# A change to a kernel

A Trainium2 kernel in Tile for eight cores. Each change is traced through the code before it is run; then its result is given, and at the end why.

## The inputs

From the reference program:

~~~python
kernel_name = 'mk_vit_tower_d1_tok_img768_r4_1c338b'
~~~

The reference program's inputs, by name, type and shape, before any split over the cores:

~~~text
x: bfloat16 [32, 3, 96, 96]
L0_tok_ln1_w: bfloat16 [768]
L0_tok_ln1_b: bfloat16 [768]
L0_tok_W: bfloat16 [768, 192]
L0_tok_b: bfloat16 [192]
L0_tok_ln2_w: bfloat16 [192]
L0_tok_ln2_b: bfloat16 [192]
L0_tok_cls: bfloat16 [1, 192]
L0_tok_pos: bfloat16 [37, 192]
L0_attn_A_re: bfloat16 [192, 64]
L0_attn_A_im: bfloat16 [192, 64]
L0_attn_B_mat: bfloat16 [192, 64]
L0_attn_C_mat: bfloat16 [192, 64]
L0_attn_delta: bfloat16 [192]
L0_ffn_gate_weight: bfloat16 [16, 192]
L0_ffn_Wg: bfloat16 [16, 768, 192]
L0_ffn_Wu: bfloat16 [16, 768, 192]
L0_ffn_Wd: bfloat16 [16, 192, 768]
L0_ffn_Ws_g: bfloat16 [384, 192]
L0_ffn_Ws_u: bfloat16 [384, 192]
L0_ffn_Ws_d: bfloat16 [192, 384]
~~~

## The kernel

This version passes the check below.

~~~python
import contextlib
import ml_dtypes
import numpy as np
from concourse import bass, mybir
BF = mybir.dt.bfloat16
FP = mybir.dt.float32
ALU = mybir.AluOpType
AF = mybir.ActivationFunctionType
ALL = [list(range(8))]
P = 128
D = 192
H = 96
ROWS = 74
TOK = 148
NT = 8 * TOK
CAP = 148
NF = 37
EPS = 1e-5
def input_shard_spec():
    ax = ("core_a", "core_b", "hbm")
    return {
        "x": (ax, None, None, None),
        "L0_attn_A_re": (ax, None),
        "L0_attn_A_im": (ax, None),
        "L0_attn_B_mat": (ax, None),
        "L0_attn_C_mat": (ax, None),
        "L0_attn_delta": (ax,),
        "L0_ffn_Wg": (ax, None, None),
        "L0_ffn_Wu": (ax, None, None),
        "L0_ffn_Wd": (ax, None, None),
    }
class Packed:
    def __init__(self):
        self.parts, self.at, self.n = [], {}, 0
    def add(self, name, a):
        a = np.asarray(a, np.float32)
        rows = a.shape[0]
        flat = a.reshape(rows, -1)
        full = np.zeros((P, flat.shape[1]), np.float32)
        full[:rows] = flat
        if full.shape[1] % 2:
            full = np.concatenate([full, np.zeros((P, 1), np.float32)], 1)
        self.at[name] = (rows, self.n, flat.shape[1])
        self.parts.append(full)
        self.n += full.shape[1]
    def array(self, dtype):
        return np.ascontiguousarray(np.concatenate(self.parts, 1).astype(dtype))
def build_constants():
    early, dft, late, fp, pick = Packed(), Packed(), Packed(), Packed(), Packed()
    early.add("ident", np.eye(P))
    half = np.zeros((P, 4))
    half[:64, 0] = half[64:, 1] = 1
    half[:64, 2] = half[64:, 3] = -1
    early.add("half", half)
    f = np.arange(NF)
    L = 2 * NF - 1
    fwd = np.zeros((ROWS, 2, 111))
    inv = np.zeros((111, 2, ROWS))
    fk3 = np.zeros((126, 3, 111))
    w = np.where(f == 0, 1.0, 2.0) / L
    for t in range(NF):
        ang = 2 * np.pi * ((f * t) % L) / L
        cos, sin = np.cos(ang), np.sin(ang)
        for e in range(2):
            r = e * NF + t
            fwd[r, e] = np.concatenate([cos - sin, -sin, cos])
            inv[:, e, r] = np.concatenate([w * (cos - sin), -w * cos, -w * sin])
        for i in range(3):
            fk3[i * 42 + t, i] = np.concatenate([cos, cos - sin, -sin - cos])
    dft.add("fwd", fwd)
    dft.add("inv", inv)
    dft.add("fk3", fk3)
    rep = np.arange(P) % 64
    ex = np.arange(P) // 64
    step = [2.0 / 64 ** (k + 1) for k in range(3)]
    late.add("blk", (ex[:, None] == ex[None, :]).astype(np.float32))
    late.add("tri", np.triu(np.ones((P, P)), 1))
    late.add("iota", np.tile(np.arange(1, CAP + 1), (P, 1)))
    late.add("emask", np.stack([np.stack([(ex == 0) * s, (ex == 1) * s], 1) for s in step], 1))
    e2 = np.zeros((98, 2))
    e2[96, 0] = e2[97, 1] = 1
    late.add("e2", e2)
    slot = np.full((P, 3), -7.0)
    slot[:, 0] = slot[:, 1] = np.arange(1, P + 1)
    for p in range(64):
        if p % 32 < CAP - P:
            slot[p, 2] = P + 1 + p % 32
    fp.add("slot", slot)
    sel = np.zeros((P, 144))
    sel[np.arange(P), 64 + np.arange(P) % 16] = 1
    late.add("sel", sel)
    hs = np.zeros((ROWS, 2, 2, 80))
    for tok in range(TOK):
        hs[tok % ROWS, tok // ROWS, tok % 2, 16 * (tok % 10 // 2) + tok // 10] = 1
    late.add("hs", hs)
    pick.add("erow", np.stack([ex == 0, ex == 0, ex == 1, ex == 1]))
    mult = np.concatenate([np.arange(6), 6 * np.arange(7)])
    fp.add("odd", -(np.arange(32) % 2.0)[:, None])
    fp.add("mult", np.tile(mult, (P, 1)))
    reset = np.ones((4, 10))
    reset[:, 0] = 0
    fp.add("reset", np.tile(reset.reshape(1, -1), (P, 1)))
    fp.add("thr0", (-1 + rep * step[0])[:, None])
    for k in range(2):
        fp.add("c%d" % k, (rep * step[k + 1] - step[k] - rep * step[k])[:, None])
    return early, dft, late, fp, pick, step
EARLY, DFT, LATE, FPC, PICK, STEP = build_constants()
def kernel(tc, ins, outs):
    nc = tc.nc
    ET = mybir.EngineType
    ins = {k: v[tuple(slice(None) for _ in v.shape)] for k, v in ins.items()}
    out = outs[0][:, :, :]
    V, S, G, T, SP = nc.vector, nc.scalar, nc.gpsimd, nc.tensor, nc.sync
    early_d = nc.inline_tensor(EARLY.array(ml_dtypes.bfloat16), name="c_early")
    dft_d = nc.inline_tensor(DFT.array(ml_dtypes.bfloat16), name="c_dft")
    late_d = nc.inline_tensor(LATE.array(ml_dtypes.bfloat16), name="c_late")
    fp_d = nc.inline_tensor(FPC.array(np.float32), name="c_fp")
    pick_d = nc.inline_tensor(PICK.array(ml_dtypes.bfloat16)[0:4], name="c_pick")
    XW = D + 2
    x2_pad = nc.dram_tensor("x2_all", [8, 160, D], BF)[:, :, :]
    x2_all = x2_pad[:, 0:TOK, :].rearrange("r (j p) f -> r j p f", j=2)
    sc_pad = nc.dram_tensor("sc_all", [8, 160, 32], BF)[:, :, :]
    sc_all = sc_pad[:, 0:TOK, :].rearrange("r (j p) f -> r j p f", j=2)
    q_d = nc.dram_tensor("q_d", [20, P], BF)[:, :]
    gpid = G.partition_id()
    with tc.sbuf_pool(name="sb", bufs=1) as sb, contextlib.ExitStack() as stack, \
            tc.manual_schedule(engines={ET.PE, ET.Activation, ET.DVE, ET.SP, ET.Pool}):
        def st(name, shape, dt=FP):
            return sb.tile(shape, dt, name=name)
        def const(tile, packed, name):
            rows, at, n = packed.at[name]
            return tile[0:rows, at:at + n]
        S.preload_act_table_set("silu_and_others")
        X = [st("X%d" % j, [36, 16, 6, 16], BF) for j in range(2)]
        def load_x(j):
            SP.dma_start(out=X[j][:].rearrange("p a b c -> p (a b c)"), in_=ins["x"][2 * j:2 * j + 2].rearrange("b c (nh ph) w -> (b c nh) (ph w)", ph=16))
        def load_abcd(eng, k):
            eng.dma_start(out=abcd[:, k, :], in_=ins[names[k]].rearrange("(i a) n -> i (a n)", a=2))
        load_x(0)
        ce = st("ce", [P, EARLY.n], BF)
        SP.dma_start(out=ce[:], in_=early_d[:, :])
        load_x(1)
        abcd = st("abcd", [12, 4, P], BF)
        names = ["L0_attn_A_re", "L0_attn_A_im", "L0_attn_B_mat", "L0_attn_C_mat"]
        dl = st("dl", [12, 2], BF)
        W = st("W", [P, 2, 3, D], BF)
        wb = st("wb", [P, 2, 2, 3], BF)
        cf = st("cf", [P, FPC.n], FP)
        b0 = st("b0", [1, D], BF)
        SP.dma_start(out=dl[:], in_=ins["L0_attn_delta"].rearrange("(i a) -> i a", a=2))
        load_abcd(SP, 0)
        SP.dma_start(out=W[:].rearrange("p h c d -> p h (c d)"), in_=ins["L0_tok_W"].rearrange("(h p c) d -> p h (c d)", h=2, c=3))
        G.dma_start(out=cf[:], in_=fp_d[:, :])
        for k in (1, 2, 3):
            load_abcd(G, k)
        for k, nm in ((0, "w"), (1, "b")):
            G.dma_start(out=wb[:, k], in_=ins["L0_tok_ln1_" + nm].rearrange("(h p c) -> p h c", h=2, c=3))
        G.dma_start(out=b0[:], in_=ins["L0_tok_b"].unsqueeze(0))
        w2 = st("w2", [ROWS, D], BF)
        b2 = st("b2", [ROWS, D], BF)
        pos = st("pos", [ROWS, D], BF)
        SP.dma_start(out=w2[:], in_=ins["L0_tok_ln2_w"].unsqueeze(0).broadcast_to([ROWS, D]))
        SP.dma_start(out=pos[:], in_=ins["L0_tok_pos"].unsqueeze(0).broadcast_to([2, NF, D]))
        for e in range(2):
            SP.dma_start(out=b2[e * NF + 1:(e + 1) * NF, :], in_=ins["L0_tok_ln2_b"].unsqueeze(0).broadcast_to([NF - 1, D]))
        SP.dma_start(out=b2[0:NF + 1:NF, :], in_=ins["L0_tok_cls"].broadcast_to([2, D]))
        Wsg = st("Wsg", [P, 3, D], BF)
        Wsu = st("Wsu", [P, 3, D], BF)
        Wsd = st("Wsd", [96, 2, 384], BF)
        Wg = st("Wg", [P, 2, 6, D], BF)
        Wu = st("Wu", [P, 2, 6, D], BF)
        Wd = st("Wd", [96, 2, 2, 768], BF)
        cd = st("cd", [P, DFT.n], BF)
        SP.dma_start(out=cd[:], in_=dft_d[:, :])
        gw = st("gw", [16, D], BF)
        SP.dma_start(out=gw[:], in_=ins["L0_ffn_gate_weight"])
        SP.dma_start(out=Wg[:].rearrange("p e i d -> p e (i d)"), in_=ins["L0_ffn_Wg"].rearrange("e (p i) d -> p e (i d)", i=6))
        SP.dma_start(out=Wu[:].rearrange("p e i d -> p e (i d)"), in_=ins["L0_ffn_Wu"].rearrange("e (p i) d -> p e (i d)", i=6))
        SP.dma_start(out=Wsu[:], in_=ins["L0_ffn_Ws_u"].rearrange("(p i) d -> p i d", i=3))
        SP.dma_start(out=Wsg[:], in_=ins["L0_ffn_Ws_g"].rearrange("(p i) d -> p i d", i=3))
        cl = st("cl", [P, LATE.n], BF)
        cp = st("cp", [4, PICK.n], BF)
        SP.dma_start(out=cl[:], in_=late_d[:, :])
        SP.dma_start(out=cp[:], in_=pick_d[:, :])
        ident = const(ce, EARLY, "ident")
        half = const(ce, EARLY, "half")
        fwd = const(cd, DFT, "fwd").rearrange("p (e f) -> p e f", e=2)
        inv = const(cd, DFT, "inv").rearrange("p (e r) -> p e r", e=2)
        fk3 = const(cd, DFT, "fk3").rearrange("p (i f) -> p i f", i=3)
        low = st("low", [96, D + 32], BF)
        G.memset(low[:], -3.0)
        wsrc = st("wsrc", [P, 512], BF)
        V.memset(wsrc[:], 1.0)
        onesb = wsrc[:, 0:P]
        XT = [[st("XT%d%d" % (j, c), [P, ROWS, 2], BF) for c in range(3)] for j in range(2)]
        for j in range(2):
            for c in range(3):
                V.memset(XT[j][c][:, 0:ROWS:NF, :], 0.0)
        rows = st("rows", [33, TOK], BF)
        V.memset(rows[:], 0.0)
        epsc = st("epsc", [P, 2])
        V.memset(epsc[:, 0:1], EPS)
        V.memset(epsc[:, 1:2], EPS * EPS)
        wbl = st("wbl", [P, 6, 33], BF)
        V.memset(wbl[:], 0.0)
        e32 = st("e32", [1, 33], BF)
        V.memset(e32[:], 0.0)
        V.memset(e32[:, 32:33], 1.0)
        qb = st("qb", [P, P], BF)
        G.memset(qb[:], 0.0)
        zrow = st("zrow", [1, 2 * D], BF)
        V.memset(zrow[:], 0.0)
        x2 = st("x2", [ROWS, 2, D], BF)
        scr = st("scr", [ROWS, 2, 32], BF)
        xsc = st("xsc", [P, 10, 32], BF)
        xall = st("xall", [P, 10, XW], BF)
        ohT = st("ohT", [P, 3, 1280], BF)
        orow = st("orow", [P, 3, D], BF)
        def warm(n, cols=512):
            for _ in range(n):
                T.matmul(pfil[:, 0:cols], lhsT=onesb, rhs=wsrc[:, 0:cols], start=True, stop=True)
        WgT = st("WgT", [96, 2, 2, 6, P], BF)
        WuT = st("WuT", [96, 2, 2, 6, P], BF)
        WdT = st("WdT", [P, 2, 6, D], BF)
        WsgT = st("WsgT", [96, 2, 3, P], BF)
        WsuT = st("WsuT", [96, 2, 3, P], BF)
        WsdT = st("WsdT", [P, 3, D], BF)
        ash = st("ash", [P, 3, 2, 5, 16], BF)
        sgs, ups = st("sgs", [P, 3, 160], BF), st("ups", [P, 3, 160], BF)
        h1 = st("h1", [ROWS, 2, D])
        h1s = st("h1s", [ROWS, 2, 2, D], BF)
        sent = st("sent", [32, TOK], BF)
        recv = st("recv", [4, 8, TOK], BF)
        pfp = stack.enter_context(tc.psum_pool(name="pfill", bufs=1))
        pfil = pfp.tile([P, 512], FP, name="pfil")
        hs = const(cl, LATE, "hs").rearrange("p (j o n) -> p j o n", j=2, o=2)
        def residual(o):
            for j in range(2):
                for k in range(2):
                    T.matmul(pfil[0:80, o * D:(o + 1) * D], lhsT=hs[:, j, o, :], rhs=h1s[:, j, k, :], start=False, stop=False)
        pa = stack.enter_context(tc.psum_pool(name="pa", bufs=3))
        def psa(name, dt=FP):
            return pa.tile([P, 512 if dt == FP else 1024], dt, name=name, tag="psa")
        with tc.psum_pool(name="p1", bufs=4) as pp:
            def ps(name, dt=FP):
                return pp.tile([P, 512 if dt == FP else 1024], dt, name=name, tag="ps")
            def flip_weight(which, e, h, copy=None, ps=psa):
                pt = ps("pt%s%d%d" % (which, e, h), BF)
                if which in "gu":
                    src, dst = (Wg, WgT) if which == "g" else (Wu, WuT)
                    for i in range(6):
                        T.transpose(out=pt[0:96, i * P:(i + 1) * P], in_=src[:, e, i, h * 96:(h + 1) * 96], identity=ident)
                    pair = dst[:, h, e], pt[0:96, 0:768].rearrange("p (i f) -> p i f", i=6)
                else:
                    for ii in range(3):
                        for hh in range(2):
                            T.transpose(out=pt[:, ii * D + hh * 96:ii * D + hh * 96 + 96], in_=Wd[:, e, hh, 3 * h + ii::6], identity=ident[0:96, 0:96])
                    pair = WdT[:, e, 3 * h:3 * h + 3, :], pt[:, 0:576].rearrange("p (i d) -> p i d", i=3)
                return copy(*pair) if copy else pair
            def flip_shared(src, dst, nm, copy=None, ps=psa):
                pt = ps("pt" + nm, BF)
                if nm == "sd":
                    for i in range(3):
                        for h in range(2):
                            T.transpose(out=pt[:, i * D + h * 96:i * D + h * 96 + 96], in_=Wsd[:, h, i::3], identity=ident[0:96, 0:96])
                    pair = WsdT[:], pt[:, 0:576].rearrange("p (i d) -> p i d", i=3)
                else:
                    for h in range(2):
                        for i in range(3):
                            T.transpose(out=pt[0:96, (h * 3 + i) * P:(h * 3 + i + 1) * P], in_=src[:, i, h * 96:(h + 1) * 96], identity=ident)
                    pair = dst[:], pt[0:96, 0:768].rearrange("p (h i f) -> p h i f", h=2, i=3)
                return copy(*pair) if copy else pair
            warm(5)
            tp = ps("tpABC", BF)
            pd = ps("pdel")
            prm = st("prm", [P, 5, 12])
            dlb = st("dlb", [12, 2, 64], BF)
            pxt0, XR = [], []
            for j in range(2):
                XR.append(st("XR%d" % j, [36, 6, 16, 16], BF))
            V.tensor_copy(XR[0][:], X[0][:].rearrange("p ph nw pw -> p nw ph pw"))
            V.tensor_copy(dlb[:], dl[:].unsqueeze(2).broadcast_to([12, 2, 64]))
            V.tensor_copy(XR[1][:], X[1][:].rearrange("p ph nw pw -> p nw ph pw"))
            def patches(j):
                pxt0.append(ps("pxt0%d" % j, BF))
                XRf = XR[j][:].rearrange("p nw ph pw -> p (nw ph pw)")
                for s in range(12):
                    T.transpose(out=pxt0[j][:, s * 36:(s + 1) * 36], in_=XRf[:, s * P:(s + 1) * P], identity=ident[0:36, 0:36])
            patches(0)
            T.matmul(pd[:, 0:12], lhsT=dlb[:].rearrange("p a n -> p (a n)"), rhs=ident[0:12, 0:12], start=True, stop=True)
            for k in (1, 0):
                T.transpose(out=tp[:, k * 12:(k + 1) * 12], in_=abcd[:, k, :], identity=ident[0:12, 0:12])
            warm(1, 128)
            patches(1)
            warm(1)
            def spread(copy, j, c):
                pv = pxt0[j][:, 0:432].rearrange("p (s b c n) -> p c b n s", s=12, b=2, c=3)
                copy(XT[j][c][:].rearrange("p (b t) h -> p b (t h)", b=2)[:, :, 2:74].rearrange("p b (n s) -> p b n s", n=6), pv[:, c])
            S.copy(prm[:, 4, :], pd[:, 0:12])
            S.copy(prm[:, 0:2, :], tp[:, 0:24].rearrange("p (k i) -> p k i", k=2))
            tp2 = ps("tpC", BF)
            for k in (2, 3):
                T.transpose(out=tp2[:, k * 12:(k + 1) * 12], in_=abcd[:, k, :], identity=ident[0:12, 0:12])
            for c in range(3):
                spread(S.copy, 1, c)
            mult = const(cf, FPC, "mult")
            dA = st("dA", [P, 2, 12])
            argr = st("argr", [P, 12, 13])
            ang = st("ang", [P, 2, 12, 13])
            angk = st("angk", [P, 2, 12, 13])
            w1f = st("w1f", [P, 6])
            Wp = st("Wp", [P, 6, D], BF)
            Wv = W[:].rearrange("p h c d -> p (h c) d")
            X2 = [[st("X2%d%d" % (j, c), [P, ROWS, 2], BF) for c in range(3)] for j in range(2)]
            def scale_w(k):
                V.tensor_scalar(Wp[:, k, :], Wv[:, k, :], w1f[:, k:k + 1], None, ALU.mult)
            mb = mult.unsqueeze(1).broadcast_to([P, 12, 13])
            V.scalar_tensor_tensor(dA[:, 1], prm[:, 1, :], float(1 / (2 * np.pi)), prm[:, 4, :], ALU.mult, ALU.mult)
            V.tensor_tensor(dA[:, 0], prm[:, 0, :], prm[:, 4, :], ALU.mult)
            V.tensor_tensor(ang[:, 0], dA[:, 1, :].unsqueeze(2).broadcast_to([P, 12, 13]), mb, ALU.mult)
            spread(V.tensor_copy, 0, 0)
            V.tensor_scalar(ang[:, 1], ang[:, 0], 0.25, None, ALU.add)
            spread(V.tensor_copy, 0, 1)
            V.tensor_scalar(angk[:], ang[:], 12582912.0, 12582912.0, ALU.add, ALU.subtract)
            spread(V.tensor_copy, 0, 2)
            V.tensor_tensor(ang[:], ang[:], angk[:], ALU.subtract)
            V.tensor_copy(w1f[:], wb[:, 0].rearrange("p h c -> p (h c)"))
            for k, to in ((0, 0), (1, 32)):
                V.tensor_copy(wbl[:, :, to], wb[:, k].rearrange("p h c -> p (h c)"))
            cw = st("cw", [P, 12, 12])
            a_re, a_im, b_m, c_m = (prm[:, k, :] for k in range(4))
            t = [cw[:, k, :] for k in range(12)]
            G.tensor_tensor(argr[:], dA[:, 0, :].unsqueeze(2).broadcast_to([P, 12, 13]), mb, ALU.mult)
            G.tensor_tensor(t[1], a_re, a_re, ALU.mult)
            G.tensor_tensor(t[2], a_im, a_im, ALU.mult)
            G.tensor_tensor(t[1], t[1], t[2], ALU.add)
            for c in range(3):
                S.activation(X2[1][c][:], XT[1][c][:], AF.Square)
            S.copy(prm[:, 2:4, :], tp2[:, 24:48].rearrange("p (k i) -> p k i", k=2))
            sc_ = st("sincos", [P, 2, 12, 13])
            S.activation(sc_[:], ang[:], AF.Sin, scale=6.283185)
            S.preload_act_table_set("natural_log_exp_and_others")
            for k in range(6):
                scale_w(k)
            V.reciprocal(t[1], t[1])
            for c in range(3):
                G.tensor_tensor(X2[0][c][:], XT[0][c][:], XT[0][c][:], ALU.mult)
            negmu = st("negmu", [1, TOK])
            musq = st("musq", [1, TOK])
            varr = st("varr", [1, TOK])
            lnv = st("lnv", [1, TOK])
            csb = st("csb", [33, D], BF)
            mag = st("mag", [P, 12, 13])
            pr1, pr2, pcb, pe = ps("pr1"), ps("pr2"), ps("pcb"), ps("pe")
            py = [ps("py0"), ps("py1")]
            def colsum(dst, j, src):
                for k in range(6):
                    T.matmul(dst[0:1, j * ROWS:(j + 1) * ROWS], lhsT=onesb[:, 0:1], rhs=src[j][k % 3][:, :, k // 3], start=k == 0, stop=k == 5)
            def embed(j):
                for k in range(6):
                    T.matmul(py[j][0:ROWS, 0:D], lhsT=XT[j][k % 3][:, :, k // 3], rhs=Wp[:, k, :], start=k == 0, stop=False)
            for j in (1, 0):
                colsum(pr1, j, XT)
            colsum(pr2, 1, X2)
            G.tensor_tensor(t[3], b_m, c_m, ALU.mult)
            G.tensor_tensor(t[3], t[3], t[1], ALU.mult)
            G.tensor_tensor(t[4], a_re, t[3], ALU.mult)
            G.tensor_tensor(t[5], a_im, t[3], ALU.mult)
            for k in range(6):
                T.matmul(pcb[0:33, 0:D], lhsT=wbl[:, k, :], rhs=Wv[:, k, :], start=k == 0, stop=False)
            T.matmul(pcb[0:33, 0:D], lhsT=e32[:], rhs=b0[:], start=False, stop=True)
            colsum(pr2, 0, X2)
            V.tensor_scalar(negmu[:], pr1[0:1, 0:TOK], -1.0 / 768, None, ALU.mult)
            V.tensor_tensor(musq[:], negmu[:], negmu[:], ALU.mult)
            V.tensor_copy(rows[0:1, :], negmu[:])
            S.activation(mag[:], argr[:], AF.Exp)
            zz = st("zz", [P, 2, 12, 13])
            V.tensor_tensor(zz[:], sc_[:], mag[:].unsqueeze(1).broadcast_to([P, 2, 12, 13]), ALU.mult)
            V.scalar_tensor_tensor(varr[:], pr2[0:1, 0:TOK], 1.0 / 768, musq[:], ALU.mult, ALU.subtract)
            for j in range(2):
                embed(j)
            S.copy(csb[:], pcb[0:33, 0:D])
            S.activation(lnv[:], varr[:], AF.Ln, bias=epsc[0:1, 0:1])
            rv4 = rows[32:33, :].rearrange("p (b t) -> p b t", b=4)[:, :, 1:NF]
            S.activation(rv4, lnv[:].rearrange("p (b t) -> p b t", b=4)[:, :, 1:NF], AF.Exp, scale=0.5)
            for j in range(2):
                T.matmul(pe[0:ROWS, j:j + 1], lhsT=varr[:, j * ROWS:(j + 1) * ROWS], rhs=epsc[0:1, 0:1], start=True, stop=True)
            for j in range(2):
                js = slice(j * ROWS, (j + 1) * ROWS)
                T.matmul(py[j][0:ROWS, 0:D], lhsT=rows[:, js], rhs=csb[:], start=False, stop=True)
            pcol = st("pcol", [ROWS, 2])
            S.activation(pcol[:], pe[0:ROWS, 0:2], AF.Identity, bias=epsc[0:ROWS, 1:2])
            addt = st("addt", [ROWS, D])
            G.tensor_tensor(addt[:], pos[:], b2[:], ALU.add)
            zi, zr = zz[:, 0, :, 1], zz[:, 1, :, 1]
            V.scalar_tensor_tensor(t[6], zr, -1.0, t[4], ALU.add, ALU.mult)
            V.tensor_tensor(t[7], zi, t[5], ALU.mult)
            V.tensor_tensor(t[8], zi, t[4], ALU.mult)
            V.scalar_tensor_tensor(t[9], zr, -1.0, t[5], ALU.add, ALU.mult)
            V.tensor_tensor(t[6], t[6], t[7], ALU.add)
            V.tensor_tensor(t[8], t[8], t[9], ALU.subtract)
            za = zz[:, :, :, 6:13]
            ca = st("ca", [P, 2, 12, 7])
            cb = st("cb", [P, 2, 12, 7])
            V.tensor_tensor(ca[:], za, t[6].unsqueeze(1).unsqueeze(3).broadcast_to([P, 2, 12, 7]), ALU.mult)
            V.tensor_tensor(cb[:], za, t[8].unsqueeze(1).unsqueeze(3).broadcast_to([P, 2, 12, 7]), ALU.mult)
            ap = st("ap", [P, 2, 12, 7])
            V.tensor_tensor(ap[:, 0], ca[:, 0], cb[:, 1], ALU.add)
            V.tensor_tensor(ap[:, 1], ca[:, 1], cb[:, 0], ALU.subtract)
            tt = [st("tt1", [P, 12, 7, 6], BF), st("tt2", [P, 12, 7, 6], BF)]
            def outer(eng, k):
                s = 1 - k
                eng.tensor_tensor(tt[k][:], ap[:, s].unsqueeze(3).broadcast_to([P, 12, 7, 6]),
                                  zz[:, s, :, 0:6].unsqueeze(2).broadcast_to([P, 12, 7, 6]), ALU.mult)
            outer(G, 1)
            outer(G, 0)
            G.memset(orow[:, 2, :], 0.0)
            lnb = st("lnb", [ROWS, 4, 2])
            def stats(n, srcs):
                bs = [st("bs%d%d" % (n, j), [ROWS, 6]) for j in range(2)]
                mv = [st("mv%d%d" % (n, j), [ROWS, 2]) for j in range(2)]
                for j in range(2):
                    V.bn_stats(bs[j][:], srcs[j])
                for j in range(2):
                    V.bn_aggr(mv[j][:], bs[j][:])
                return mv
            def rstd(n, j, mv, bias):
                rs = st("rs%d%d" % (n, j), [ROWS, 1])
                S.activation(lnb[:, n, j:j + 1], mv[:, 1:2], AF.Ln, bias=bias)
                S.activation(rs[:], lnb[:, n, j:j + 1], AF.Exp, scale=-0.5)
                return rs
            zh = st("zh", [ROWS, 2, D])
            h0 = st("h0", [ROWS, 2, D])
            mv2, rs2 = stats(0, [py[j][0:ROWS, 0:D] for j in range(2)]), []
            for j in range(2):
                rs2.append(rstd(0, j, mv2[j], pcol[:, j:j + 1]))
            for j in range(2):
                V.scalar_tensor_tensor(zh[:, j], py[j][0:ROWS, 0:D], mv2[j][:, 0:1], w2[:], ALU.subtract, ALU.mult)
            u = st("u", [ROWS, 2, D], BF)
            for j in range(2):
                V.scalar_tensor_tensor(h0[:, j], zh[:, j], rs2[j][:], addt[:], ALU.mult, ALU.add)
            flip_weight("g", 0, 0, S.copy)
            u00 = flip_weight("u", 0, 0)
            pk = ps("pk")
            T.matmul(pk[0:126, 0:8], lhsT=zrow[:, 0:126], rhs=zrow[:, 0:8], start=True, stop=False)
            for k in (1, 0):
                for g in range(4):
                    T.matmul(pk[0:126, 2 * g:2 * g + 2], lhsT=tt[k][:].rearrange("p i a b -> p (i a b)")[:, 126 * g:126 * g + 126],
                             rhs=half[:, 2 * k:2 * k + 2], start=False, stop=k == 0 and g == 3)
            kmine = st("kmine", [126, 8], BF)
            S.copy(kmine[:], pk[0:126, 0:8])
            kall = st("kall", [126, 8, 8], BF)
            with tc.collective(replica_groups=ALL, shared_outs=[kall[:]], sems=1, stream="k") as cc:
                inc = cc.remote_dma_broadcast_einops(kall[:], kmine[:], remote_sem=cc.sems[0], repeat="R p f -> S p R f")
                cc.wait_inc(cc.sems[0], inc, acquire=[kall[:]])
            G.memset(Wd[0:1, 0, 0, 0:2], 0.0)
            SP.dma_start(out=Wd[:].rearrange("p e h f -> p (e h) f"), in_=ins["L0_ffn_Wd"].rearrange("e (h p) f -> p (e h) f", h=2))
            SP.dma_start(out=Wsd[:], in_=ins["L0_ffn_Ws_d"].rearrange("(h p) f -> p h f", h=2))
            G.dma_start(out=x2_pad[:, TOK:160, :], in_=low[:, 0:D])
            G.dma_start(out=sc_pad[:, TOK:160, :], in_=low[:, D:D + 32])
            G.memset(ohT[64:P, 2, :], 0.0)
            G.memset(sgs[:, :, TOK:160], 0.0)
            G.memset(ups[:, :, TOK:160], 0.0)
            mv3, rs3 = stats(1, [h0[:, j] for j in range(2)]), []
            for j in range(2):
                rs3.append(rstd(1, j, mv3[j], epsc[0:ROWS, 0:1]))
            pgt = ps("pgt", BF)
            for h in range(2):
                T.transpose(out=pgt[0:96, h * 16:(h + 1) * 16], in_=gw[:, h * 96:(h + 1) * 96], identity=ident[0:16, 0:16])
            g01 = flip_weight("g", 0, 1)
            u01 = flip_weight("u", 0, 1)
            gts = st("gts", [96, 2, 16, 2], BF)
            S.copy(gts[:], pgt[0:96, 0:32].rearrange("p (h e) -> p h e", h=2).unsqueeze(3).broadcast_to([96, 2, 16, 2]))
            pkf = ps("pkf")
            for i in range(3):
                T.matmul(pkf[0:111, 64 * i:64 * i + 64], lhsT=fk3[:, i, :], rhs=kall[:].rearrange("p r f -> p (r f)"), start=True, stop=True)
            kf = st("kf", [111, D], BF)
            S.copy(kf[:].rearrange("p (g i a) -> p i g a", i=3, a=2), pkf[0:111, 0:D].rearrange("p (i g a) -> p i g a", i=3, a=2))
            S.copy(*u00)
            S.copy(*g01)
            S.copy(*u01)
            pu = [ps("pu0"), ps("pu1")]
            for j in range(2):
                V.tensor_scalar(u[:, j], h0[:, j], mv3[j][:, 0:1], rs3[j][:], ALU.subtract, ALU.mult)
                for e in range(2):
                    T.matmul(pu[j][0:111, e * D:(e + 1) * D], lhsT=fwd[:, e, :], rhs=u[:, j, :], start=True, stop=True)
            Y = st("Y", [111, 2, 2, D], BF)
            pi = [ps("pi0"), ps("pi1")]
            for j in range(2):
                V.tensor_tensor(Y[:, j], pu[j][0:111, 0:2 * D].rearrange("p (e d) -> p e d", e=2), kf[:].unsqueeze(1).broadcast_to([111, 2, D]), ALU.mult)
                for e in range(2):
                    T.matmul(pi[j][0:ROWS, 0:D], lhsT=inv[:, e, :], rhs=Y[:, j, e, :], start=e == 0, stop=e == 1)
            for j in range(2):
                V.tensor_tensor(h1[:, j], h0[:, j], pi[j][0:ROWS, 0:D], ALU.add)
            mv4, rs4 = stats(2, [h1[:, j] for j in range(2)]), []
            for j in range(2):
                rs4.append(rstd(2, j, mv4[j], epsc[0:ROWS, 0:1]))
            S.preload_act_table_set("silu_and_others")
            G.tensor_copy(h1s[:, :, 0], h1[:])
            G.tensor_tensor(h1s[:, :, 1], h1[:], h1s[:, :, 0], ALU.subtract)
            for j in range(2):
                V.tensor_scalar(x2[:, j], h1[:, j], mv4[j][:, 0:1], rs4[j][:], ALU.subtract, ALU.mult)
            with tc.collective(replica_groups=ALL, shared_outs=[x2_all], sems=1, stream="x2") as cc:
                inc = cc.remote_dma_broadcast_einops(x2_all, x2[:], remote_sem=cc.sems[0], repeat="R p j f -> S R j p f")
                cc.wait_inc(cc.sems[0], inc, acquire=[x2_all])
            late_copies = [flip_shared(Wsu, WsuT, "su"), flip_shared(Wsg, WsgT, "sg"), warm(1, 256), flip_shared(Wsd, WsdT, "sd", ps=ps), flip_weight("d", 0, 0, ps=ps)]
            xt = st("xt", [96, 2, 2, ROWS], BF)
            pxt = ps("pxt", BF)
            for j in range(2):
                for h in range(2):
                    o = (h * 2 + j) * ROWS
                    T.transpose(out=pxt[0:96, o:o + ROWS], in_=x2[:, j, h * 96:(h + 1) * 96], identity=ident[0:ROWS, 0:ROWS])
            V.tensor_copy(xt[:], pxt[0:96, 0:4 * ROWS].rearrange("p (h j r) -> p h j r", h=2, j=2))
            V.tensor_copy(*late_copies[3])
            V.tensor_copy(*late_copies[4])
            xtf = xt[:].rearrange("p h j r -> p h (j r)")
            pg = ps("pg")
            for h in range(2):
                T.matmul(pg[0:32, 0:TOK], lhsT=gts[:, h].rearrange("p e k -> p (e k)"), rhs=xtf[:, h, :], start=h == 0, stop=h == 1)
            th = st("th", [32, TOK])
            thh = st("thh", [32, TOK], BF)
            S.activation(thh[:], pg[0:32, 0:TOK], AF.Tanh, scale=0.5)
            S.activation(th[:], pg[0:32, 0:TOK], AF.Tanh, scale=0.5)
            V.scalar_tensor_tensor(sent[:], thh[:], const(cf, FPC, "odd"), th[:], ALU.mult, ALU.add)
            with tc.collective(replica_groups=ALL, shared_outs=[recv[:]], sems=1, stream="th") as cc:
                inc = cc.remote_dma_broadcast_einops(recv[:], sent[:], remote_sem=cc.sems[0], rearrange="R (S e) f -> S e R f")
                cc.wait_inc(cc.sems[0], inc, acquire=[recv[:]])
            for k in (0, 1):
                S.copy(*late_copies[k])
            T.matmul(pfil[0:80, 0:2 * D], lhsT=zrow[:, 0:80], rhs=zrow[:, 0:2 * D], start=True, stop=False)
            residual(0)
            flip_weight("u", 1, 0, S.copy)
            pst = ps("pst", BF)
            for j in range(2):
                T.transpose(out=pst[0:ROWS, j * 32:(j + 1) * 32], in_=sent[:, j * ROWS:(j + 1) * ROWS], identity=ident[0:32, 0:32])
            residual(1)
            V.tensor_copy(scr[:], pst[0:ROWS, 0:64].rearrange("p (j c) -> p j c", j=2))
            with tc.collective(replica_groups=ALL, shared_outs=[sc_all], sems=1, stream="sc") as cc:
                inc = cc.remote_dma_broadcast_einops(sc_all, scr[:], remote_sem=cc.sems[0], repeat="R p j f -> S R j p f")
                cc.wait_inc(cc.sems[0], inc, acquire=[sc_all])
            SP.dma_start(out=xsc[:], in_=sc_pad.rearrange("r (q i) f -> (r q) i f", i=10))
            for k in range(2):
                SP.dma_start(out=xall[k * 64:(k + 1) * 64, :, 0:D], in_=x2_pad[4 * k:4 * k + 4].rearrange("r (q i) f -> (r q) i f", i=10))
        blk, tri, iota = (const(cl, LATE, n) for n in ("blk", "tri", "iota"))
        emask = const(cl, LATE, "emask").rearrange("p (k e) -> p k e", k=3)
        with tc.psum_pool(name="pn", bufs=1) as psn:
            pn = psn.tile([P, 512], FP, name="pn")
            ps = psa
            with tc.psum_pool(name="prows", bufs=1) as prw:
                ND = 672
                NA = NT - ND
                srow = [prw.tile([P, 1024], FP, name="srow0"), prw.tile([P, 512], FP, name="srow1")]
                erow = const(cp, PICK, "erow")
                at = 0
                while at < NT:
                    r, off = divmod(at, TOK)
                    g, col = (0, at) if at < ND else (1, at - ND)
                    n = min((r + 1) * TOK - at, 512 - col % 512, (ND if g == 0 else NT) - at)
                    T.matmul(srow[g][:, col:col + n], lhsT=erow, rhs=recv[:, r, off:off + n], start=True, stop=True)
                    at += n
                junk = st("junk", [P, ND], BF)
                junka = st("junka", [P, NA], BF)
                thr = const(cf, FPC, "thr0")
                def shared_up(k):
                    wt, dst = ((WsgT, sgs), (WsuT, ups))[k]
                    pd_ = ps("psh%d" % k)
                    for i in range(3):
                        for h in range(2):
                            T.matmul(pd_[:, i * TOK:(i + 1) * TOK], lhsT=wt[:, h, i, :], rhs=xtf[:, h, :], start=h == 0, stop=h == 1)
                    S.activation(dst[:, :, 0:TOK], pd_[:, 0:3 * TOK].rearrange("p (i t) -> p i t", i=3), (AF.Silu, AF.Copy)[k])
                def fill(cols=256, dst=pn):
                    T.matmul(dst[:, 512 - cols:512], lhsT=onesb, rhs=wsrc[:, 0:cols], start=True, stop=True)
                def shared_mul(i):
                    gv, uv = (x[:, i].rearrange("p (r s o) -> p o s r", s=5, o=2) for x in (sgs, ups))
                    G.tensor_tensor(ash[:, i], gv, uv, ALU.mult)
                def first():
                    flip_weight("g", 1, 1, S.copy)
                def second():
                    shared_up(0)
                    shared_up(1)
                def third():
                    dcp.append(flip_weight("d", 0, 1))
                    flip_weight("u", 1, 1, S.copy)
                    dcp.append(flip_weight("d", 1, 0))
                    fill(512)
                dcp = []
                extra = [first, second, third]
                indbs = []
                for k in range(3):
                    if k == 2:
                        shared_mul(0)
                        sT = st("sT", [P, 2, 10])
                        sv = xsc[:, :, bass.ds(gpid * 4, 4)].rearrange("p i (e k) -> p e i k", k=2)
                        G.tensor_tensor(sT[:], sv[:, :, :, 0], sv[:, :, :, 1], ALU.add)
                        shared_mul(1)
                        shared_mul(2)
                        for e in range(2):
                            G.tensor_scalar(xall[:, :, D + e], sT[:, e], 0.5, 0.5, ALU.mult, ALU.add)
                    cnt, sga = st("cnt%d" % k, [P, 1]), st("sga%d" % k, [P, 1])
                    V.tensor_scalar(junk[:], srow[0][:, 0:ND], thr, -(CAP - NA / 2.0), ALU.is_ge, ALU.add, accum_out=cnt[:])
                    S.activation(junka[:], srow[1][:, 0:NA], AF.Sign, scale=-1.0, bias=thr, accum_out=sga[:])
                    extra[k]()
                    if k < 2:
                        ind = st("ind%d" % k, [P, 1], BF)
                        V.scalar_tensor_tensor(ind[:], sga[:], 0.5, cnt[:], ALU.mult, ALU.is_le)
                        T.matmul(pn[:, k:k + 1], lhsT=blk, rhs=ind[:], start=True, stop=True)
                        qk = st("qk%d" % k, [P, 1])
                        G.tensor_tensor(qk[:], thr, const(cf, FPC, "c%d" % k), ALU.add)
                        nx = st("thr%d" % (k + 1), [P, 1])
                        V.scalar_tensor_tensor(nx[:], pn[:, k:k + 1], STEP[k], qk[:], ALU.mult, ALU.add)
                        thr = nx[:]
                        indb = st("indb%d" % k, [P, 2], BF)
                        G.tensor_tensor(indb[:], ind[:].broadcast_to([P, 2]), emask[:, k], ALU.mult)
                        indbs.append(indb)
                    else:
                        ind = st("ind%d" % k, [P, 1])
                        indb = st("indb%d" % k, [P, 2], BF)
                        V.scalar_tensor_tensor(ind[:], sga[:], 0.5, cnt[:], ALU.mult, ALU.is_le)
                        V.tensor_scalar(indb[:], emask[:, k], ind[:], None, ALU.mult)
                        indbs.append(indb)
                        for kk in range(3):
                            T.matmul(pn[:, 8:10], lhsT=onesb, rhs=indbs[kk][:], start=kk == 0, stop=kk == 2)
                        V.tensor_copy(*dcp[0])
                        S.copy(*dcp[1])
            with tc.psum_pool(name="pf1", bufs=1) as pf1, tc.psum_pool(name="p3", bufs=2) as pb:
                pots = [pf1.tile([P, 512], FP, name="pf1"), pfil]
                def psb(name, dt=FP):
                    return pb.tile([P, 512 if dt == FP else 1024], dt, name=name, tag="psb")
                base = st("base", [80, 2, D])
                def shared_down(o):
                    for i in range(3):
                        T.matmul(pfil[0:80, o * D:(o + 1) * D], lhsT=ash[:, i, o].rearrange("p s r -> p (s r)"), rhs=WsdT[:, i, :], start=False, stop=o == 1 and i == 2)
                flip_weight("g", 1, 0, S.copy, psb)
                flip_weight("d", 1, 1, S.copy)
                mk = st("mk", [P, 2, 2, 10], BF)
                ge = st("ge", [P, 2, 10], BF)
                tot = pn[:, 8:10].unsqueeze(2).broadcast_to([P, 2, 10])
                lowest = -1.0 - STEP[0] - STEP[1]
                V.scalar_tensor_tensor(mk[:, 0], tot, lowest, sT[:], ALU.add, ALU.is_lt)
                V.scalar_tensor_tensor(ge[:], tot, lowest - STEP[2], sT[:], ALU.add, ALU.is_le)
                V.tensor_tensor(mk[:, 1], ge[:], mk[:, 0], ALU.subtract)
                scn = st("scn", [P, 4, 10], BF)
                V.tensor_tensor_scan(scn[:].rearrange("p s i -> p (s i)"), const(cf, FPC, "reset"), mk[:].rearrange("p k e i -> p (k e i)"), 0.0, ALU.mult, ALU.add)
                T.matmul(pn[:, 16:20], lhsT=tri, rhs=scn[:, :, 9], start=True, stop=False)
                T.matmul(pn[:, 18:20], lhsT=onesb, rhs=scn[:, 0:2, 9], start=False, stop=True)
                shared_down(0)
                shared_down(1)
                pf_ = st("pfx", [P, 4, 10])
                V.tensor_tensor(pf_[:], scn[:], pn[:, 16:20].unsqueeze(2).broadcast_to([P, 4, 10]), ALU.add)
                V.tensor_tensor(pf_[:], pf_[:], mk[:].rearrange("p k e i -> p (k e) i"), ALU.mult)
                qq = st("qq", [P, 2, 10])
                V.tensor_tensor(qq[:], pf_[:, 0:2], pf_[:, 2:4], ALU.add)
                G.tensor_copy(qb[:, 0:20], qq[:].rearrange("p e i -> p (e i)"))
                pqt = ps("pqt", BF)
                qt = st("qt", [20, P], BF)
                qrow = st("qrow", [P, 3, 1280], BF)
                act = st("act", [P, 2, 6, CAP], BF)
                sgc = st("sgc", [P, 4])
                main, tail = slice(0, P), slice(P, CAP)
                pups, sges = {}, {}
                def up_mm(e, k):
                    banks = {(0, 0): (ps, psb), (0, 1): (psb, ps), (1, 0): (ps, ps), (1, 1): (psb, psb)}[e, k]
                    pups[e, k] = banks[0]("peg%d%d" % (e, k)), banks[1]("peu%d%d" % (e, k))
                    for wt, pd_ in zip((WgT, WuT), pups[e, k]):
                        for ii in range(3):
                            for h in range(2):
                                T.matmul(pd_[:, ii * CAP:(ii + 1) * CAP], lhsT=wt[:, h, e, 3 * k + ii, :], rhs=xg[0:96, e, h, :], start=h == 0, stop=h == 1)
                slot = const(cf, FPC, "slot")
                def place(k):
                    m = P if k < 2 else 64
                    V.tensor_scalar(ohT[0:m, k, :], qrow[0:m, k, :], slot[0:m, k:k + 1], None, ALU.is_equal)
                def up_act(e, k, part=None):
                    pg_, pu_ = pups[e, k]
                    if part is not True:
                        sges[e, k] = st("sge%d%d" % (e, k), [P, 3 * CAP], BF)
                        S.activation(sges[e, k][:], pg_[:, 0:3 * CAP], AF.Silu)
                    if part is not False:
                        if e == 1:
                            place(k)
                        V.tensor_tensor(act[:, e, 3 * k:3 * k + 3, :].rearrange("p i c -> p (i c)"), sges[e, k][:], pu_[:, 0:3 * CAP], ALU.mult)
                def down_mm(e):
                    po = (ps, psb)[e]("po%d" % e)
                    for i in range(6):
                        T.matmul(po[:, 0:D], lhsT=act[:, e, i, main], rhs=WdT[:, e, i, :], start=i == 0, stop=i == 5)
                    return po
                def down_tail(e):
                    tl = slice(32 * e, 32 * e + CAP - P)
                    for i in range(6):
                        T.matmul(pots[e][tl, 32:32 + D], lhsT=act[:, e, i, tail], rhs=WdT[:, e, i, :], start=i == 0, stop=i == 5)
                    V.tensor_scalar(orow[tl, 2, :], pots[e][tl, 32:32 + D], sgc[tl, 2:3], None, ALU.mult)
                oh = st("oh", [P, 10, 2, CAP], BF)
                xg = st("xg", [98, 2, 2, CAP], BF)
                e2 = const(cl, LATE, "e2")
                pxgs = [None, None]
                pooled = [(0, 8), (0, 9), (1, 9), (1, 8)]
                def one_hot(eng, e, i):
                    eng.tensor_scalar(oh[:, i, e, :], iota, qq[:, e, i:i + 1], None, ALU.is_equal)
                def gather(e, part):
                    if part[0] == 0:
                        pxgs[e] = [(psb, ps)[e]("pxg%d%d" % (e, h)) for h in range(2)]
                    for i in part:
                        for h in range(2):
                            m = 96 + 2 * h
                            T.matmul(pxgs[e][h][0:m, 0:CAP], lhsT=xall[:, i, h * 96:h * 96 + m], rhs=oh[:, i, e, :], start=i == 0, stop=i == 9)
                    if part[-1] == 9:
                        V.tensor_copy(xg[0:96, e, 0, :], pxgs[e][0][0:96, 0:CAP])
                        S.copy(xg[:, e, 1, :], pxgs[e][1][0:98, 0:CAP])
                for e, i in pooled:
                    one_hot(G, e, i)
                base1 = st("base1", [16, 2, D])
                bparts = [st("bpart%d" % k, [80, 2, D], BF) for k in range(2)]
                def slot_rows():
                    T.transpose(out=pqt[:, 0:P], in_=qb[:], identity=ident)
                    S.copy(qt[:], pqt[0:20, 0:P])
                    SP.dma_start(out=q_d, in_=qt[:])
                    for e in range(2):
                        SP.dma_start(out=qrow[:, e, :], in_=q_d[10 * e:10 * e + 10].rearrange("a p -> (a p)").unsqueeze(0).broadcast_to([P, 1280]))
                    SP.dma_start(out=qrow[0:64, 2, :], in_=q_d.rearrange("(e i) p -> e (i p)", e=2).unsqueeze(1).broadcast_to([2, 32, 1280]))
                    S.copy(base[:], pfil[0:80, 0:2 * D].rearrange("p (o f) -> p o f", o=2))
                    SP.dma_start(out=base1[:], in_=base[16:32])
                    S.copy(bparts[0][:], base[:])
                for e, n in ((0, 8), (1, 4)):
                    for i in range(n):
                        one_hot(V, e, i)
                gather(0, range(2))
                slot_rows()
                gather(0, range(2, 10))
                for i in range(4, 8):
                    one_hot(V, 1, i)
                gather(1, range(3))
                up_mm(0, 0)
                up_act(0, 0, False)
                gather(1, range(3, 10))
                up_mm(0, 1)
                up_act(0, 0, True)
                up_act(0, 1)
                up_mm(1, 0)
                up_act(1, 0)
                up_mm(1, 1)
                up_act(1, 1)
                po = down_mm(0)
                for e in range(2):
                    T.matmul(pn[:, 24 + e:25 + e], lhsT=xg[96:98, e, 1, main], rhs=e2[96:98, e:e + 1], start=True, stop=True)
                    T.matmul(pn[32 * e:32 * e + CAP - P, 26:27], lhsT=xg[96:98, e, 1, tail], rhs=e2[96:98, e:e + 1], start=True, stop=True)
                S.copy(sgc[:, 0:2], pn[:, 24:26])
                for e in range(2):
                    tl = slice(32 * e, 32 * e + CAP - P)
                    S.copy(sgc[tl, 2:3], pn[tl, 26:27])
                S.mul(orow[:, 0, :], po[:, 0:D], sgc[:, 0:1])
                place(2)
                down_tail(0)
                down_tail(1)
                V.tensor_tensor(bparts[1][:], base[:], bparts[0][:], ALU.subtract)
                po = down_mm(1)
                S.mul(orow[:, 1, :], po[:, 0:D], sgc[:, 1:2])
                groups = [[0, 1], [2, 3], [4, 5], [6, 7], [8], [9]]
                where = {i: (gi, a) for gi, grp in enumerate(groups) for a, i in enumerate(grp)}
                yps, rvs = [], []
                for gi, grp in enumerate(groups):
                    yps.append(st("yp%d" % gi, [P, len(grp), D], BF))
                    rvs.append(st("rv%d" % gi, [P, len(grp), D], BF))
                with tc.collective(replica_groups=ALL, shared_outs=[r[:] for r in rvs], sems=6, stream="y") as cc:
                    incs = []
                    pts = {}
                    def back(i, ks):
                        gi, a = where[i]
                        if a == 0 and ks[0] == 0:
                            pts[gi] = (psb if gi in (1, 3, 5) else ps)("pyo%d" % i)
                        for k in ks:
                            T.matmul(pts[gi][:, a * D:(a + 1) * D], lhsT=ohT[:, k, i * P:(i + 1) * P], rhs=orow[:, k, :], start=k == 0, stop=k == 1)
                    ahead = (0, 2, 4)
                    for k in (0, 2):
                        for i in ahead:
                            back(i, [k])
                    for gi, grp in enumerate(groups):
                        yp = yps[gi]
                        for i in grp:
                            back(i, [1] if i in ahead else [0, 2, 1])
                        (S.copy if gi in (1, 3, 5) else V.tensor_copy)(yp[:].rearrange("p i d -> p (i d)"), pts[gi][:, 0:len(grp) * D])
                        incs.append(cc.remote_dma_broadcast_einops(rvs[gi][:].rearrange("p i d -> p (i d)"), yp[:].rearrange("p i d -> p (i d)"),
                                                                   remote_sem=cc.sems[gi], rearrange="R (S p) f -> S (R p) f"))
                    for gi in range(6):
                        cc.wait_inc(cc.sems[gi], incs[gi], acquire=[rvs[gi][:]])
                sel = const(cl, LATE, "sel")
                fin = st("fin", [80, 2, 2 * D], BF)
                fall = st("fall", [80, 8, 4 * D], BF)
                spots = [slice(32 * (b // 2), 32 * (b // 2) + 15) for b in range(5)]
                part = [fall[spots[b], :, 2 * D * (b % 2):2 * D * (b % 2) + 2 * D] for b in range(5)]
                with tc.collective(replica_groups=ALL, shared_outs=part, sems=5, stream="fin") as cc:
                    incs = []
                    reds = [(ps, psb)[b % 2]("red%d" % b) for b in range(5)]
                    def reduce(b, more):
                        for o in range(2):
                            gi, a = where[2 * b + o]
                            T.matmul(reds[b][0:80, o * D:(o + 1) * D], lhsT=sel[:, 64 - 32 * (b // 2):144 - 32 * (b // 2)], rhs=rvs[gi][:, a, :], start=not more, stop=not more or o == 1)
                    for b in range(5):
                        if b == 2:
                            for k in range(2):
                                T.matmul(reds[3][0:80, 0:2 * D], lhsT=ident[0:80, 16:96], rhs=bparts[k][:].rearrange("p o f -> p (o f)"), start=k == 0, stop=False)
                        reduce(b, b == 3)
                        dst, got = fin[spots[b], b % 2], reds[b][spots[b], 0:2 * D]
                        if b == 3:
                            S.copy(dst, got)
                        else:
                            add = base1[0:15] if b == 1 else base[spots[b]]
                            V.tensor_tensor(dst, got, add.rearrange("p o f -> p (o f)"), ALU.add)
                        incs.append(cc.remote_dma_broadcast_einops(part[b], dst, remote_sem=cc.sems[b], repeat="R p f -> S p R f"))
                    for b in range(5):
                        cc.wait_inc(cc.sems[b], incs[b], acquire=[part[b]])
                for k, (at, n, rows) in enumerate(((0, 4, 15), (4, 2, 15), (6, 2, 15), (8, 2, 14))):
                    dst = bass.AP(outs[0], D * at, [[10 * D, rows], [TOK * D, 8], [1, n * D]])
                    lo, c = 32 * (at // 4), at % 4 * D
                    (SP, S)[k % 2].dma_start(out=dst, in_=fall[lo:lo + rows, :, c:c + n * D])
~~~

## The check

Each version is built for the chip and then run in the instruction-level simulator with its race detector on. The run must end, and the outputs must be finite and agree with the reference within bounds. A version can fail by a data race, a semaphore race, a deadlock, NaN or inf, wrong values, a read of memory that it has not written, or a refusal by the build. The simulator fills memory that was never written with NaN and refuses most reads of bytes that still belong to an earlier tile. Tile gives a tile its slot at its first write; tiles of one tag take their slots in the order in which the code first writes them, while other ready work may be reordered; a deadlock over slots is found when the kernel is built. The race detector takes semaphore waits and drains, with what follows from them, as order. Queue order serves between TensorE's matmuls and transposes, except in the row-tile case below; on another engine it does not order a compute instruction's write after an earlier compute instruction's read, whatever the distance. It also counts as data races, when nothing orders them, two engines on one PSUM bank and 32-partition quadrant, reads included; two matmuls from different row tiles of one tiling mode into one bank and quadrant; and two Pool instructions in which different Q7 cores both read or both write the same 16 partitions, the cores being counted from each operand's start partition. A wait on an engine's compute instruction covers its earlier compute instructions. Most reads of SBUF or PSUM bytes last written under another tensor's name are refused, padding included.

## Change 1, to the kernel above

~~~diff
--- before.py
+++ after.py
@@ -121,6 +121,7 @@
     x2_all = x2_pad[:, 0:TOK, :].rearrange("r (j p) f -> r j p f", j=2)
     sc_pad = nc.dram_tensor("sc_all", [8, 160, 32], BF)[:, :, :]
     sc_all = sc_pad[:, 0:TOK, :].rearrange("r (j p) f -> r j p f", j=2)
+    sg_d = nc.dram_tensor("sg_d", [2, 160], BF)[:, :]
     q_d = nc.dram_tensor("q_d", [20, P], BF)[:, :]
     gpid = G.partition_id()
     with tc.sbuf_pool(name="sb", bufs=1) as sb, contextlib.ExitStack() as stack, \
@@ -655,6 +656,7 @@
                 qt = st("qt", [20, P], BF)
                 qrow = st("qrow", [P, 3, 1280], BF)
                 act = st("act", [P, 2, 6, CAP], BF)
+                sgb = st("sgb", [P, 4], BF)
                 sgc = st("sgc", [P, 4])
                 main, tail = slice(0, P), slice(P, CAP)
                 pups, sges = {}, {}
@@ -705,6 +707,10 @@
                     if part[-1] == 9:
                         V.tensor_copy(xg[0:96, e, 0, :], pxgs[e][0][0:96, 0:CAP])
                         S.copy(xg[:, e, 1, :], pxgs[e][1][0:98, 0:CAP])
+                        SP.dma_start(out=sg_d[e:e + 1, 0:CAP], in_=xg[96 + e:97 + e, e, 1, :])
+                        if e == 1:
+                            SP.dma_start(out=sgb[:, 0:2], in_=sg_d[:, main].rearrange("e c -> c e"))
+                            SP.dma_start(out=sgb[0:64, 2:3], in_=sg_d[:, P:P + 32].unsqueeze(2))
                 for e, i in pooled:
                     one_hot(G, e, i)
                 base1 = st("base1", [16, 2, D])
@@ -739,13 +745,8 @@
                 up_mm(1, 1)
                 up_act(1, 1)
                 po = down_mm(0)
-                for e in range(2):
-                    T.matmul(pn[:, 24 + e:25 + e], lhsT=xg[96:98, e, 1, main], rhs=e2[96:98, e:e + 1], start=True, stop=True)
-                    T.matmul(pn[32 * e:32 * e + CAP - P, 26:27], lhsT=xg[96:98, e, 1, tail], rhs=e2[96:98, e:e + 1], start=True, stop=True)
-                S.copy(sgc[:, 0:2], pn[:, 24:26])
-                for e in range(2):
-                    tl = slice(32 * e, 32 * e + CAP - P)
-                    S.copy(sgc[tl, 2:3], pn[tl, 26:27])
+                S.copy(sgc[:, 0:2], sgb[:, 0:2])
+                S.copy(sgc[:, 2:3], sgb[:, 2:3])
                 S.mul(orow[:, 0, :], po[:, 0:D], sgc[:, 0:1])
                 place(2)
                 down_tail(0)
@@ -807,7 +808,7 @@
                         incs.append(cc.remote_dma_broadcast_einops(part[b], dst, remote_sem=cc.sems[b], repeat="R p f -> S p R f"))
                     for b in range(5):
                         cc.wait_inc(cc.sems[b], incs[b], acquire=[part[b]])
-                for k, (at, n, rows) in enumerate(((0, 4, 15), (4, 2, 15), (6, 2, 15), (8, 2, 14))):
+                for k, (at, n, rows) in enumerate(((0, 2, 15), (2, 2, 15), (4, 4, 15), (8, 2, 14))):
                     dst = bass.AP(outs[0], D * at, [[10 * D, rows], [TOK * D, 8], [1, n * D]])
                     lo, c = 32 * (at // 4), at % 4 * D
                     (SP, S)[k % 2].dma_start(out=dst, in_=fall[lo:lo + rows, :, c:c + n * D])
~~~

### Trace

1. The diff, hunk by hunk.
 - A DRAM tensor `sg_d` [2, 160] bf16 is added.
 - An SBUF tile `sgb` [128, 4] bf16 is added, 8 bytes of data per partition.
 - In `gather`, after the two `xg` copies, each expert e sends one row to `sg_d`. At e == 1, two loads fill columns 0:2 and column 2 of `sgb`.
 - Four matmuls into `pn` columns 24:27 and three Scalar copies out of `pn` go away. Two Scalar copies from `sgb` to `sgc` replace them.
 - The four output DMAs are regrouped from (4,2,2,2) to (2,2,4,2) column blocks.

2. Values carried. The removed matmul used `lhsT=xg[96:98, e, 1, main]` with `rhs=e2[96:98, e:e + 1]`. `e2[96, 0] = e2[97, 1] = 1`, so it picked row 96 for e = 0 and row 97 for e = 1. The new store reads `xg[96 + e:97 + e, e, 1, :]`, the same rows. `xg` is bf16 on both paths, so the gate value is the same number. This hunk keeps the mathematics.

3. The store. For e = 0, `out=sg_d[0:1, 0:148]` takes a [1, 148] source at partition 96. For e = 1 it is `sg_d[1:2, 0:148]` from partition 97. The source is written by `S.copy(xg[:, e, 1, :], pxgs[e][1][0:98, 0:CAP])`, which covers partitions 0 to 97 and comes just before it in the code. SP waits on Scalar through the wait Tile generates. Both sides have 148 elements. After both stores the written part of `sg_d` is columns 0 to 147 of each row; columns 148 to 159 have no writer in the printed code.

4. First load. `sgb[:, 0:2]` takes `sg_d[:, main].rearrange("e c -> c e")`: 128 x 2 elements, source step 1 over c and 160 over e. Every column 0 to 127 is written. The innermost step is 160 elements, so the Trainium skill's DMA page gives one descriptor per element: 256 of them, far below 65,535 per engine. It is slow but legal, and no dtype changes. The DRAM round trip is ordered the same way as `q_d`: the loads follow the stores by Tile's dependency tracking, with a wait on completion.

5. Second load. `out=sgb[0:64, 2:3]`, `in_=sg_d[:, P:P + 32].unsqueeze(2)`. The source is columns 128 to 159 of two rows, shape [2, 32, 1], 64 elements, and the destination has 64 elements. The intent puts expert e's tail at partitions 32e onward, which matches `tl = slice(32 * e, 32 * e + CAP - P)`. Question: are all 32 columns written? CAP - P = 148 - 128 = 20. Columns 128 to 147 are written in step 3. Columns 148 to 159, 12 per row and 24 elements in all, are not. The DMA reads them into partitions 20 to 31 and 52 to 63. This is a read of DRAM that no instruction has written. The other padded buffers show the contrast: `G.dma_start(out=x2_pad[:, TOK:160, :], in_=low[:, 0:D])` and its `sc_pad` twin fill their pads, and `sgs[:, :, TOK:160]` is memset. No such line exists for `sg_d`.

6. The Scalar copies. `S.copy(sgc[:, 0:2], sgb[:, 0:2])` reads 128 partitions of columns 0 and 1, all written in step 4. `S.copy(sgc[:, 2:3], sgb[:, 2:3])` reads 128 partitions of column 2. The only writer of column 2 is the load of step 5, onto partitions 0 to 63. Partitions 64 to 127 are never written: `sgb` has no memset and no other destination names it. So this instruction reads 64 unwritten SBUF elements on every schedule, and also passes on the 24 elements of step 5. The removed loop copied only `sgc[tl, 2:3]`, 20 partitions per expert, and so never met this.

7. Would the unwritten values reach an output? `down_tail` uses `sgc[tl, 2:3]`, partitions 0 to 19 and 32 to 51, all written. `S.mul(orow[:, 0, :], ..., sgc[:, 0:1])` and its twin use columns 0 and 1. So the NaN fill stays in `sgc` partitions 20 to 31, 52 to 63 and 64 to 127 of column 2, which nothing consumes. Values in the output would be right; the offence is the read itself.

8. Ordering of the rest. `sgc` is written by Scalar and read by Scalar's `S.mul` and by Vector in `down_tail`; Tile's waits serve these. With the `pn` writes removed, the last readers of `pn` in this part are the Vector `pf_` instruction and its relatives, so no PSUM conflict is added. `e2` stays loaded but unread, which harms nothing. No semaphore is shared by hand in the changed lines, and no pool tag changes slot order: `sgb` is a new name in a bufs = 1 pool, with small growth.

9. The output DMAs. `spots[b]` starts at 32 * (b // 2), and `part[b]` takes columns from 2D * (b % 2). Trip k = 0: at 0, lo = 0, c = 0, columns 0:2D, which is part 0. k = 1: at 2, lo = 0, c = 2D, columns 2D:4D, part 1. k = 2: at 4, n = 4, lo = 32, c = 0, columns 0:4D, parts 2 and 3. k = 3: at 8, lo = 64, c = 0, part 4, 14 rows. With 15 rows the last token is 10 * 14 + 7 = 147, inside 148; part 4 with 14 rows ends at 139. All ten columns are covered once and `fall` rows lie within `spots`. The regrouping is sound.

10. Weighing. Two reads of never-written memory are certain on every schedule: the DMA from `sg_d` columns 148 to 159, then the copy of `sgb[64:128, 2]`. The DMA comes first, since the copy waits for it. No order, space or shape fault stands ahead of them. NaN would also appear on the way in `sgc`, yet the cause met first is the read of unwritten bytes. The forecast is a refusal of that read.

Verdict before the run: it reads memory that it has not written, or goes out of bounds (chance of passing: 4 in 100).

### Result

The version produced NaN or inf.

~~~text
concourse.bass_interp.WorkerFailure: Worker process crashed during simulation: 1 (exit code 1), 2 (exit code 1), 3 (exit code 1), 4 (exit code 1), 5 (exit code 1), 6 (exit code 1), 7 (exit code 1), 8 (exit code 1)
Worker 1 raised bass_rust.NonfiniteError: sg_d has 24 nan elements, 37.5%
(The other workers' errors are in this exception's `raised`, and on stderr.)
~~~

## Trying a fix

Step 5 found it: `sg_d has 24 nan elements, 37.5%` is 24 of the 64 elements of `sg_d[:, P:P + 32]`. Step 6 names the twin slip, `sgb[:, 2:3]`. A repair loads and copies only the 20 tail entries per expert, all that `down_tail` uses, so no filler is needed.

~~~diff
--- before.py
+++ after.py
@@ -711,5 +711,6 @@
                         if e == 1:
                             SP.dma_start(out=sgb[:, 0:2], in_=sg_d[:, main].rearrange("e c -> c e"))
-                            SP.dma_start(out=sgb[0:64, 2:3], in_=sg_d[:, P:P + 32].unsqueeze(2))
+                            for k in range(2):
+                                SP.dma_start(out=sgb[32 * k:32 * k + CAP - P, 2:3], in_=sg_d[k:k + 1, tail].rearrange("e c -> c e"))
                 for e, i in pooled:
                     one_hot(G, e, i)
@@ -747,5 +748,7 @@
                 po = down_mm(0)
                 S.copy(sgc[:, 0:2], sgb[:, 0:2])
-                S.copy(sgc[:, 2:3], sgb[:, 2:3])
+                for e in range(2):
+                    tl = slice(32 * e, 32 * e + CAP - P)
+                    S.copy(sgc[tl, 2:3], sgb[tl, 2:3])
                 S.mul(orow[:, 0, :], po[:, 0:D], sgc[:, 0:1])
                 place(2)
~~~

Each tail load now reads `sg_d` columns 128 to 147 of one row, which the store of that row wrote, and each copy reads just the partitions that its load filled. One more DMA and one more Scalar copy are added, with no new space. Tile orders the round trip by completion waits. The remaining risk is a fault in the later part, such as the output DMAs, that the crash hid; their column and row counts hold. Chance of passing: 86 in 100.

The patched version passed the check.

The run confirms the two hunks together on a simulator, and neither was tested alone; the patched version was not run on a chip. The patch cures the fault: every load and copy of the tail now takes written bytes only. It keeps the gate's route through `sg_d` and the output regrouping, and costs one more DMA and one more Scalar copy. Filling the pad of `sg_d` and copying only `sgb[0:64, 2:3]` into `sgc[0:64, 2:3]` would be another way; it was not run.

## Why change 1 failed

The deciding rule comes from the check, which fills memory that was never written with NaN, and from the message, which shows that a DMA's read of such elements in DRAM is reported as nonfinite, whether or not anything uses the values later.

Before the change these lines were safe because the gate values went from `xg` through `pn`, and the copies took `pn[:, 24:26]` and `pn[tl, 26:27]`, exactly what the four matmuls had written.

The stray values were never used: `down_tail` reads `sgc[tl, 2:3]`, partitions 0 to 19 and 32 to 51. On a chip the 24 pad values and the unwritten partitions of `sgb` would be copied only into rows of `sgc` that nothing reads, so only the checker objects.

The trace in hindsight. The cause and its place were right, but the kind of failure was not. Step 5 decided it.

Step 10 is false in "The forecast is a refusal of that read": the run raised `NonfiniteError` for `sg_d`. Step 10 itself noted that NaN would appear "on the way", but placed it only in `sgc`; the NaN was already reported in `sg_d`.

Recounted, the other numbers hold: 256 elements in the first load, 20 tail columns, 64 unwritten partitions of `sgb`, last token 147. No run shows step 6's second fault, since the run ended earlier; the patched version no longer has it. That version passes with the output regrouping unchanged, which agrees with step 9.

To carry over. When a value is rerouted through a new padded DRAM buffer, compare the columns each load takes with the columns its store writes, and the partitions each later copy takes with those the loads fill; an unwritten pad read by a DMA can be reported as NaN even if nothing uses it.
